# A change to a kernel

A Trainium2 kernel in raw Bass. Each change is traced through the code before it is run; then its result is given, and at the end why.

## The inputs

The reference program's inputs, by name, type and shape:

~~~text
L0_attn_x: float32 [32, 256, 128]
L0_attn_w_qkv: float32 [384, 128]
L0_attn_b_qkv: float32 [384]
L0_attn_w1_write: float32 [64, 128]
L0_attn_w2_write: float32 [64, 128]
L0_attn_w1_read: float32 [64, 128]
L0_attn_w2_read: float32 [64, 128]
L0_attn_w_out: float32 [128, 128]
L0_attn_b_out: float32 [128]
L0_attn_decay_logits: float32 [16]
L0_attn_bias_scale: float32 [16]
L0_ffn_Wg: float32 [128, 8]
L0_ffn_W1: float32 [8, 128, 256]
L0_ffn_W2: float32 [8, 128, 256]
L0_ffn_W3: float32 [8, 256, 128]
L0_c: float32 [32, 128]
L0_wmod: float32 [128, 768]
~~~

## The kernel

This version passes the check below. Parts that the changes do not touch are left out, as marked.

~~~python
import concourse.bass as bass
from concourse import mybir
from contextlib import ExitStack
fp32 = mybir.dt.float32
f32r = mybir.dt.float32r
bf16 = mybir.dt.bfloat16
i32 = mybir.dt.int32
u32 = mybir.dt.uint32
ALU = mybir.AluOpType
ACT = mybir.ActivationFunctionType
AX = mybir.AxisListType
P = 128
NB, T, D = 32, 256, 128
H, DH, PD = 16, 8, 4
NT = T // P
E, HF = 8, 256
NS, NM, NR = 6, 14, 6
COMP_K = ((0, 3, 0), (3, 2, 1), (5, 1, 2))
COMP_Q = ((0, 3, 0), (3, 2, 0), (5, 1, 0))
CAP = NB * T + P
ROW = D + 2
TILES = 136
RING = 8
XROWS = E * CAP + 8 * P
YROWS = 2 * NB * T + 16 * P
NV = NM + NR
RAW0 = NS * NM
TOP = NS * NV
SCALE = float(DH) ** -0.5
EPS = 1e-5
MASK = -1e30
class Signal:
    def __init__(self, sem, per):
        self.sem, self.per = sem, per
def wait(eng, signal, batch, k=None):
    value = batch * signal.per + (signal.per if k is None else k)
    if not isinstance(value, int) or value > 0:
        eng.wait_ge(signal.sem, value)
# ... lines 39 to 52 stand in the diff
    return slice(start, start + count) if isinstance(start, int) else bass.ds(start, count)
def one(batch):
    return span(batch, 1)
def live(batch):
    return not isinstance(batch, int) or 0 <= batch < NB
def before(n, b):
    bank, m = JOBS[n][3], n
    while True:
        m -= 1
        if m < 0:
            m, b = len(JOBS) - 1, b - 1
        if JOBS[m][3] == bank and live(b + JOBS[m][2]):
            return JOBS[m][1], b + JOBS[m][2]
        if isinstance(b, int) and b < -5:
            return None
def iterations(engine, body):
    for b in range(-4, 4):
        body(b, b % 2)
    with engine.Fori(2, NB // 2 - 2) as i:
        body(i * 2, 0)
        body(i * 2 + 1, 1)
# ... lines 74 to 80 stand in the diff
        def sb(stack, name, shape, dt=fp32):
            return stack.enter_context(nc.sbuf_tensor(name, shape, dt))
        held = []
        def sem(name):
            held.append(nc.alloc_semaphore(name=name))
            return held[-1]
        def release(mark):
            with nc.Block() as block:
                @block.gpsimd
                def _(pool):
                    nc.clear_and_free_semaphores(held[mark:])
            del held[mark:]
        def signal(name, per=1):
            return Signal(sem(name), per)
        x_all = sb(whole, "x_all", [P, NB * NT * D])
        run = sb(whole, "run", [P, E], bf16)
        onesb = sb(whole, "onesb", [P, P], bf16)
        ecol = sb(whole, "ecol", [P, E])
        tile_no = sb(whole, "tile_no", [1, TILES])
        pads = sb(whole, "pads", [P, 16, ROW])
        xg = nc.dram_tensor("xg", (XROWS, ROW), fp32).ap()
        yab = nc.dram_tensor("yab", (YROWS, D), fp32).ap()
        kq_rows = [nc.dram_tensor(f"kq_rows{n}", (2, TOP, H, T), bf16).ap() for n in range(2)]
        mod_rows = nc.dram_tensor("mod_rows", (NB, 3 * D), fp32).ap()
        mod = sb(whole, "mod", [P, 6, NB])
        ident = sb(whole, "ident", [P, P])
        mod_stored, zeros_stored = sem("mod_stored"), sem("zeros_stored")
        attention = whole.enter_context(ExitStack())
        a = lambda name, shape, dt=fp32: sb(attention, name, shape, dt)
        w_proj = a("w_proj", [P, 640])
        w_outT = a("w_outT", [P, P])
        bias_kq = a("bias_kq", [P, 2])
# ... lines 113 to 132 left out
def setup(nc, stack, sem, sb, v):
    x, mod, ident = v["x"], v["mod"], v["ident"]
    w_proj, decay = v["w_proj"], v["decay"]
    with stack:
# ... lines 137 to 165 left out
        with nc.Block() as block:
# ... lines 167 to 177 left out
            def _(pool):
# ... lines 179 to 217 left out
                for n in range(2):
                    for kq, half in ((0, 1), (1, 0)):
                        main = v["kq_rows"][n][kq, 0:RAW0].rearrange("(s r) h t -> r h s t", s=NS)[DH:NM]
# ... lines 221 to 331 left out
def attend(nc, whole, stack, sb, sem, signal, v):
# ... lines 333 to 337 left out
    with stack.enter_context(ExitStack()):
# ... lines 339 to 360 left out
        st1 = a("st1", [P, NT, 6]); mv1 = a("mv1", [P, NT, 2]); ve1 = a("ve1", [P, NT]); rs1 = a("rs1", [P, NT])
        st2 = a("st2", [P, NT, 6]); mv2 = a("mv2", [P, NT, 2]); ve2 = a("ve2", [P, NT]); rs2 = a("rs2", [P, NT])
        xhat = a("xhat", [P, NT, D])
# ... lines 364 to 375 left out
        attnT = a("attnT", [P, T])
# ... lines 377 to 391 left out
        ready = {j: signal("ready_" + j) for _, j, _, _ in JOBS}
        used = {j: signal("used_" + j) for _, j, _, _ in JOBS}
        sp_settled, dve_settled, pool_settled, init = sem("sp_settled"), sem("dve_settled"), sem("pool_settled"), sem("init")
        stats, var, rstd, normed = signal("stats", 2), signal("var"), signal("rstd"), signal("normed")
        stats2, var2, rstd2, normed2 = signal("stats2", 2), signal("var2"), signal("rstd2"), signal("normed2")
        norm_step, norm_step2 = signal("norm_step", 2), signal("norm_step2", 3)
# ... lines 398 to 403 left out
        rows_loaded = [signal(f"rows_loaded{n}", 48) for n in range(2)]
        pre_ready, maxed = signal("pre_ready", 8), signal("maxed", 8)
# ... lines 406 to 428 left out
        with nc.Block() as block:
            @block.sync
            def _(sp):
                def hold(signal, batch, k=None):
                    wait(sp, signal, batch, k)
                    settle(sp, sp_settled)
                def mod_rows(jb, par):
                    hold(staged, jb - 2)
                    sp.dma_start(mod_row[par][:].rearrange("p m d -> p (m d)"),
                                 v["mod_rows"][one(jb), 0:2 * D].broadcast_to([P, 2 * D])).then_inc(mod_loaded[par].sem, 16)
                def slots(par, kq, rows):
                    if rows == "raw":
                        return kq_rows[par][kq, RAW0:TOP].rearrange("(s r) h t -> (r h) s t", s=NS)
                    main = kq_rows[par][kq, 0:RAW0].rearrange("(s r) h t -> r h s t", s=NS)
                    main = main[0:DH] if rows == "dims" else main[DH:NM]
                    return main.rearrange("r h s t -> (r h) s t")
                def spread(dst, parts, kq, done):
                    for s0, count, part in COMP_K if kq == 0 else COMP_Q:
                        src = parts[:, part:part + 1].broadcast_to([parts.shape[0], count, parts.shape[2]]) if kq == 0 else parts[:, 0:count]
                        sp.dma_start(dst[:, s0:s0 + count], src).then_inc(done, 16)
                def store_dims(jb, par):
                    hold(dim_low, jb)
                    for kq in range(2):
                        spread(slots(par, kq, "dims"), dim_part[:, :, kq], kq, dims_stored.sem)
                def store_lines(jb, par):
                    hold(line_low, jb)
                    for kq in range(2):
                        half = slice(kq * P, kq * P + P)
                        spread(slots(par, kq, "raw"), line_part[:, :, kq * T:(kq + 1) * T], kq, lines_stored.sem)
                        spread(slots(par, kq, "decayed")[:, :, half], line_part[:, :, 2 * T + kq * P:2 * T + (kq + 1) * P], kq, lines_stored.sem)
                def load_rows(jb, par, half):
                    heads = slice(8 * half, 8 * half + 8)
                    hold(dims_stored, jb)
                    hold(lines_stored, jb)
                    hold(sc_ready, jb - 2, 4 * half + 4)
                    hold(inc_ready, jb - 2, 4 * half + 4)
                    hold(pre_ready, jb - 2, 4 * half + 4)
                    done = rows_loaded[half].sem
                    sp.dma_start(KT[par][0:TOP, heads, :], kq_rows[par][0, :, heads, :]).then_inc(done, 16)
                    sp.dma_start(QF[par][0:RAW0, heads, :], kq_rows[par][1, 0:RAW0, heads, :]).then_inc(done, 16)
                    sp.dma_start(QI[par][RAW0:TOP, heads, :], kq_rows[par][1, RAW0:TOP, heads, :]).then_inc(done, 16)
                def load_peaks(jb, par, half):
                    hold(used[f"max{half}"], jb)
                    sp.dma_start(QF[par][TOP:TOP + 3, 8 * half:8 * half + 8, :], peakT[half][:]).then_inc(peak_loaded[half].sem, 16)
                def body(b, par):
                    if live(b + 1):
                        load_rows(b + 1, 1 - par, 1)
                    if live(b):
                        load_peaks(b, par, 1)
                    if live(b + 2):
                        store_lines(b + 2, par)
                        load_rows(b + 2, par, 0)
                    if live(b + 1):
                        load_peaks(b + 1, 1 - par, 0)
                    if live(b - 1):
                        mod_rows(b - 1, 1 - par)
                    if live(b + 3):
                        store_dims(b + 3, 1 - par)
                sp.wait_ge(v["mod_stored"], 16)
                sp.wait_ge(v["zeros_stored"], 16 * 4)
                sp.wait_ge(init, 2)
                iterations(sp, body)
            @block.tensor
            def _(pe):
                def incidences(b, par, p):
                    if p % 4 == 0:
                        wait(pe, rows_loaded[p // 4], b)
                    wait(pe, weighed, b, p)
                    for n in range(2):
                        h = 2 * p + n
                        for t in range(NT):
                            blk = slice(t * P, (t + 1) * P)
                            last = nc.tensor.matmul(inc[:, n, t, :], KT[par][:, h, blk], QI[par][:, h, blk],
                                                    start=True, stop=True)
                    last.then_inc(inc_ready.sem, 1)
                def scores(b, par, p):
                    wait(pe, exped, b, p)
                    if p % 4 == 0:
                        wait(pe, peak_loaded[p // 4], b)
                    for n in range(2):
                        h = 2 * p + n
                        nc.tensor.matmul(sc[:, n, 0:T], KT[par][:, h, 0:P], QF[par][:, h, :], start=True, stop=False)
                        nc.tensor.matmul(sc[:, n, T:3 * P], KT[par][:, h, P:T], QF[par][:, h, P:T], start=False, stop=False)
                        last = nc.tensor.matmul(diagonal(sc, n), causal[:], identb[:].unsqueeze(1).broadcast_to([P, 2, P]),
                                                start=False, stop=True)
                    last.then_inc(sc_ready.sem, 1)
                def prescores(b, par, p):
                    if p % 4 == 0:
                        wait(pe, rows_loaded[p // 4], b)
                    wait(pe, maxed, b, p)
                    for n in range(2):
                        h = 2 * p + n
                        nc.tensor.matmul(pre[:, n, 0:P], QF[par][0:TOP, h, 0:P], KT[par][0:TOP, h, 0:P], start=True, stop=False)
                        nc.tensor.matmul(pre[:, n, P:3 * P], QF[par][0:TOP, h, P:T], KT[par][0:TOP, h, :], start=False, stop=False)
                        last = nc.tensor.matmul(diagonal(pre, n), identb[:], causal[:].unsqueeze(1).broadcast_to([P, 2, P]),
                                                start=False, stop=True)
                    last.then_inc(pre_ready.sem, 1)
                def values_out(b, par, p):
                    if p == 0:
                        wait(pe, used["v"], b)
                    if p % 4 == 0:
                        wait(pe, head_out, b, p // 4)
# ... lines 531 to 539 left out
                def job(n, b, par):
# ... lines 541 to 547 left out
                    if name == "norm":
                        wait(pe, normed, jb)
                        for t in range(NT):
                            last = nc.tensor.transpose(B[:, t * P:(t + 1) * P], xhat[:, t, :], ident[:])
                    elif name == "kq":
                        wait(pe, used["norm"], jb)
# ... lines 554 to 556 left out
                    elif name[:-1] == "line" and name != "lineT":
                        t = int(name[-1])
                        wait(pe, used["norm"], jb)
                        nc.tensor.matmul(B[:, 64:256], hT[par][:, 1 + t * P:1 + (t + 1) * P], w_proj[:, 448:640], start=True, stop=True)
                        last = nc.tensor.matmul(B[:, 0:64], hT[par][:, t * P:(t + 1) * P], w_proj[:, 384:448], start=True, stop=True)
                    elif name == "lineT":
# ... lines 563 to 566 left out
                    elif name == "v":
                        wait(pe, used["norm"], jb)
# ... lines 569 to 583 left out
                    elif name == "attnT":
                        wait(pe, used["head1"], jb)
                        for t in range(NT):
                            last = nc.tensor.transpose(B[:, t * P:(t + 1) * P], attn[:, t, :], ident[:])
                    elif name == "out":
                        wait(pe, used["attnT"], jb)
                        last = nc.tensor.matmul(B[:, 0:T], w_outT[:], attnT[:], start=True, stop=True)
                    elif name == "res":
                        wait(pe, used["out"], jb)
                        for t in range(NT):
                            last = nc.tensor.transpose(B[:, t * P:(t + 1) * P], yT[:, t * P:(t + 1) * P], ident[:])
                    elif name == "norm2":
                        wait(pe, staged, jb)
                        for t in range(NT):
                            last = nc.tensor.transpose(B[:, t * P:(t + 1) * P], stage[par][:, t, 0, 0:D], ident[:])
                    elif name == "rank":
                        wait(pe, hot_added, jb)
                        wait(pe, run_added, jb - 1)
                        nc.tensor.matmul(B[:, 0:NT * E], trib[:], hot_sum[:].rearrange("p t e -> p (t e)"),
                                         start=True, stop=False)
                        nc.tensor.matmul(B[:, E:2 * E], onesb[:], hot_sum[:, 0, :], start=False, stop=False)
                        last = nc.tensor.matmul(B[:, 0:NT * E].rearrange("p (t e) -> p t e", t=NT), onesb[:],
                                                run[:].unsqueeze(1).broadcast_to([P, NT, E]), start=False, stop=True)
                    elif name == "route":
                        wait(pe, used["norm2"], jb)
                        for t in range(NT):
                            last = nc.tensor.matmul(B[:, t * E:(t + 1) * E], h2T[:, t * P:(t + 1) * P], v["wg_sb"][:],
                                                    start=True, stop=True)
                    last.then_inc(ready[name].sem, 1)
                def body(b, par):
                    for p in range(8):
                        if p == 0 and live(b) and not live(b - 1):
                            incidences(b, par, 0)
                        if live(b):
                            scores(b, par, p)
                        if p < 7 and live(b):
                            incidences(b, par, p + 1)
                        if p == 7 and live(b) and live(b + 1):
                            incidences(b + 1, 1 - par, 0)
                        small = [n for n, (slot, name, off, bk) in enumerate(JOBS) if slot == p]
                        for n in small[:1]:
# ... lines 625 to 631 stand in the diff
                            values_out(b, par, p - 1)
                        if p == 0 and live(b - 1):
                            values_out(b - 1, 1 - par, 7)
                        for n in small[2:]:
                            job(n, b, par)
                pe.wait_ge(init, 2)
                iterations(pe, body)
            @block.vector
            def _(dve):
                def body(b, par):
                    for p in range(8):
                        if p == 0 and live(b) and not live(b - 1):
                            weigh(b, 0)
                        if live(b):
                            wait(dve, sc_ready, b, p + 1)
                            wait(dve, weighed, b, p + 1)
                            diag = sc[:, :, 0:512].rearrange("p n (t k) -> p n t k", t=2)[:, :, :, 0:P]
                            nc.vector.tensor_tensor(diag, diag, tt[p % 2][:], ALU.add).then_inc(added.sem, 1)
                        if p < 7 and live(b):
                            weigh(b, p + 1)
                        if p == 7 and live(b) and live(b + 1):
                            weigh(b + 1, 0)
                        pb, pp = prescore(b, p)
                        if live(pb):
                            half, i = pp // 4, 2 * (pp % 4)
                            wait(dve, pre_ready, pb, pp + 1)
                            nc.vector.reduce_max(peak[half][:, i:i + 2, :],
                                                 pre[:, :, 0:3 * P].rearrange("p n (g k) -> p n g k", g=3), AX.X)\
                              .then_inc(maxed.sem, 1)
                            if pp % 4 == 3:
                                split_peaks(pb, half)
                        extras(b, par, p)
                def weigh(b, p):
                    wait(dve, inc_ready, b, p + 1)
                    wait(dve, added, b, p - 1)
                    nc.vector.tensor_tensor(
                        tt[p % 2][:], inc[:], decay[:, 2 * p:2 * p + 2, :].unsqueeze(2).broadcast_to([P, 2, NT, P]),
                        ALU.mult).then_inc(weighed.sem, 1)
                def split_peaks(jb, half):
                    wait(dve, maxed, jb, 4 * half + 4)
                    q = peak_q[:].rearrange("p t h -> p h t")
                    nc.vector.tensor_tensor(q, peak[half][:, :, 0:2], peak[half][:, :, 0:3:2], ALU.max).then_inc(peak_step.sem, 1)
                    wait(dve, peak_step, jb, 4 * half + 1)
                    wait(dve, ready[f"max{half}"], jb - 1)
                    part = peak_part[half]
                    nc.vector.tensor_scalar(part[:, :, 0, :], peak_q[:], -1.0, None, ALU.mult).then_inc(peak_step.sem, 1)
                    wait(dve, peak_step, jb, 4 * half + 2)
                    nc.vector.scalar_tensor_tensor(out=peak_rest[:, 0], in0=peak_q[:], scalar=-1.0, in1=part[:, :, 0, :],
                                                   op0=ALU.mult, op1=ALU.subtract).then_inc(peak_step.sem, 1)
                    wait(dve, peak_step, jb, 4 * half + 3)
                    nc.vector.tensor_copy(part[:, :, 1, :], peak_rest[:, 0]).then_inc(peak_step.sem, 1)
                    wait(dve, peak_step, jb, 4 * half + 4)
                    nc.vector.tensor_tensor(part[:, :, 2, :], peak_rest[:, 0], part[:, :, 1, :], ALU.subtract).then_inc(peak_split.sem, 1)
                def first_stats(jb):
                    wait(dve, normed, jb - 1)
                    settle(dve, dve_settled)
                    for t in range(NT):
                        nc.vector.bn_stats(st1[:, t, :], x_all[:, span(jb * T + t * D, D)]).then_inc(stats.sem, 1)
                    wait(dve, stats, jb, 2)
                    wait(dve, rstd, jb - 1)
                    settle(dve, dve_settled)
                    for t in range(NT):
# ... lines 694 to 700 stand in the diff
                        wait(dve, used["route"], jb)
                        settle(dve, dve_settled)
                        for t in range(NT):
                            last = nc.vector.max(top[:, t, :], lg[:, t, :])
                        last.then_inc(route_step.sem, 1)
                        wait(dve, route_step, jb, 1)
                        settle(dve, dve_settled)
                        for t in range(NT):
                            last = nc.vector.max_index(topi[:, t, :], top[:, t, :], lg[:, t, :])
                        last.then_inc(route_step.sem, 1)
                        wait(dve, gap_exp, jb - 1)
                        nc.vector.tensor_tensor(gap[:], top[:, :, 1], top[:, :, 0], ALU.subtract).then_inc(gapped.sem, 1)
                        wait(dve, route_step, jb, 2)
                        nc.vector.tensor_copy(topf[:], topi[:]).then_inc(route_step.sem, 1)
                    if p == 1 and live(b - 1):
                        heads_norm(b - 1, 1)
                    if p == 1 and live(b - 3):
                        jb = b - 3
                        wait(dve, route_step, jb, 3)
                        nc.vector.tensor_tensor(
                            hot[:], v["iota8"][:].unsqueeze(1).unsqueeze(1).broadcast_to([P, NT, 2, E]),
                            topf[:, :, 0:2].unsqueeze(3).broadcast_to([P, NT, 2, E]), ALU.is_equal)\
                          .then_inc(route_step.sem, 1)
                        wait(dve, route_step, jb, 4)
                        wait(dve, run_added, jb - 1)
                        wait(dve, ready["rank"], jb - 1)
                        nc.vector.tensor_tensor(hot_sum[:], hot[:, :, 0, :], hot[:, :, 1, :], ALU.add)\
                          .then_inc(hot_added.sem, 1)
                    if p == 3 and live(b - 3):
                        jb, mine = b - 3, stage[1 - par]
                        wait(dve, ready["rank"], jb)
                        B = bank[BANK["rank"]]
                        nc.vector.tensor_tensor(slot_at[:], B[:, 0:NT * E].rearrange("p (t e) -> p t e", t=NT),
                                                v["ebase"][:].unsqueeze(1).broadcast_to([P, NT, E]), ALU.add)\
                          .then_inc(used["rank"].sem, 1)
                        wait(dve, hot_added, jb)
                        nc.vector.tensor_tensor(run[:], run[:], hot_sum[:, 0, :], ALU.add).then_inc(route_step.sem, 1)
                        wait(dve, used["rank"], jb)
                        nc.vector.tensor_tensor(slot_pick[:], hot[:],
                                                slot_at[:].unsqueeze(2).broadcast_to([P, NT, 2, E]), ALU.mult)\
                          .then_inc(route_step.sem, 1)
                        wait(dve, route_step, jb, 5)
                        nc.vector.tensor_tensor(run[:], run[:], hot_sum[:, 1, :], ALU.add).then_inc(run_added.sem, 1)
                        wait(dve, route_step, jb, 6)
                        nc.vector.reduce_sum(slot_f[:].rearrange("p t k -> p (t k)"),
                                             slot_pick[:].rearrange("p t k e -> p (t k) e"), AX.X)\
                          .then_inc(route_step.sem, 1)
                        wait(dve, gap_exp, jb)
                        nc.vector.tensor_scalar(eg1[:], egap[:], 1.0, None, ALU.add).then_inc(route_step.sem, 1)
                        wait(dve, route_step, jb, 7)
                        wait(dve, scattered, jb - 1)
                        nc.vector.tensor_copy(slot_i[:], slot_f[:]).then_inc(slots_ready.sem, 1)
                        wait(dve, route_step, jb, 8)
                        nc.vector.reciprocal(mine[:, :, 0, D + 1], eg1[:]).then_inc(route_step.sem, 1)
# ... lines 755 to 761 stand in the diff
                        wait(dve, ready["res"], jb)
                        xs = x_all[:, span(jb * T, T)]
                        nc.vector.tensor_tensor(xs, bank[BANK["res"]][:, 0:T], xs, ALU.add).then_inc(used["res"].sem, 1)
                        wait(dve, used["res"], jb)
                        wait(dve, normed2, jb - 1)
                        settle(dve, dve_settled)
                        for t in range(NT):
                            nc.vector.bn_stats(st2[:, t, :], x_all[:, span(jb * T + t * D, D)]).then_inc(stats2.sem, 1)
                        wait(dve, stats2, jb, 2)
                        wait(dve, rstd2, jb - 1)
                        settle(dve, dve_settled)
# ... lines 773 to 779 stand in the diff
                        nc.vector.reduce_sum(norm_sq[:], square[:].rearrange("p k c h -> p k h c"), AX.X).then_inc(sums.sem, 1)
                        wait(dve, sums, jb)
                        wait(dve, logged, jb - 1)
                        nc.vector.tensor_scalar(norm_half[:], norm_sq[:], 1e-24, -0.5, ALU.max, ALU.mult)
                        nc.vector.tensor_scalar(norm_sq[:], norm_sq[:], 1e-24, None, ALU.max).then_inc(clamped.sem, 1)
                    if p == 7 and live(b - 2):
                        jb = b - 2
                        wait(dve, ready["route"], jb)
                        wait(dve, route_step, jb - 1, 2)
                        B = bank[BANK["route"]]
                        nc.vector.tensor_copy(lg[:], B[:, 0:NT * E].rearrange("p (t e) -> p t e", t=NT))\
                          .then_inc(used["route"].sem, 1)
                def heads_norm(jb, half):
                    wait(dve, ready[f"head{half}"], jb)
                    wait(dve, used[f"head{1 - half}"], jb if half else jb - 1)
                    B = bank[BANK[f"head{half}"]][:, :].rearrange("p (t q r) -> p t q r", t=NT, r=32)
                    nc.vector.reciprocal(rden[:], B[:, :, :, DH]).then_inc(recip.sem, 1)
                    wait(dve, recip, jb, half + 1)
                    if half == 0:
                        wait(dve, ready["attnT"], jb - 1)
                    nc.vector.tensor_tensor(
                        attn[:, :, 64 * half:64 * half + 64].rearrange("p t (q d) -> p t q d", d=DH), B[:, :, :, 0:DH],
                        rden[:].unsqueeze(3).broadcast_to([P, NT, 8, DH]), ALU.mult).then_inc(used[f"head{half}"].sem, 1)
                nc.vector.memset(three_halves[:], 1.5)
                for n in range(2):
                    nc.vector.memset(QF[n][:], 0.0)
                    nc.vector.memset(QI[n][:], 0.0)
                    nc.vector.memset(KT[n][96:P], 1.0)
                    nc.vector.memset(VP[n][:], 0.0)
                    last = nc.vector.memset(hT[n][:, 0:1], 0.0)
                last.then_inc(init, 1)
                dve.wait_ge(init, 1)
# ... lines 812 to 817 left out
            def _(act):
                def evacuate(name, jb, par):
                    B = bank[BANK[name]]
                    wait(act, ready[name], jb)
                    done = used[name].sem
                    if name == "norm":
                        wait(act, ready["v"], jb - 2)
                        nc.scalar.activation(hT[par][:, 1:T + 1], B[:, 0:T], ACT.Identity, bias=mod[:, 0, one(jb)],
                                             scale=mod[:, 1, one(jb)]).then_inc(done, 1)
                    elif name == "kq":
# ... lines 828 to 832 left out
                        wait(act, used["kq"], jb)
                        wait(act, dims_stored, jb - 1)
                        nc.scalar.activation(dim_part[:, 0], dim_val[:], ACT.Copy).then_inc(dim_high.sem, 1)
                    elif name == "lineT":
# ... lines 837 to 849 left out
                        wait(act, peak_loaded[half], jb - 1)
                        nc.scalar.activation(peakT[half][:], B[0:24, 0:T], ACT.Copy).then_inc(done, 1)
                    elif name == "attnT":
                        nc.scalar.activation(attnT[:], B[:, 0:T], ACT.Copy).then_inc(done, 1)
                    elif name == "out":
                        wait(act, ready["res"], jb - 1)
                        nc.scalar.activation(yT[:], B[:, 0:T], ACT.Identity, bias=v["gate_bias"][:, one(jb)],
                                             scale=mod[:, 2, one(jb)]).then_inc(done, 1)
                    elif name == "norm2":
                        wait(act, ready["route"], jb - 1)
                        nc.scalar.activation(h2T[:], B[:, 0:T], ACT.Copy).then_inc(done, 1)
                def exponentials(b, p):
                    wait(act, added, b, p + 1)
                    wait(act, pv_ready, b, p - 1)
                    nc.scalar.activation(PT[p % 2][:], sc[:, :, 0:3 * P], ACT.Exp).then_inc(exped.sem, 1)
                def heads_out(jb, half):
                    wait(act, pv_ready, jb, 4 * half + 4)
                    wait(act, ready[f"head{1 - half}"], jb if half else jb - 1)
                    nc.scalar.activation(headT[:], pv[:, :, :].rearrange("p q t -> p (q t)"),
                                         ACT.Copy).then_inc(head_out.sem, 1)
                def body(b, par):
                    for p in range(8):
                        if live(b):
                            exponentials(b, p)
                        small = [(name, off) for slot, name, off, bk in JOBS if slot == p and live(b + off)]
                        for name, off in small:
                            if name[:-1] != "head" and name not in ("res", "route", "rank"):
                                evacuate(name, b + off, (par + off) % 2)
                        if p == 0 and live(b - 1):
                            heads_out(b - 1, 1)
                        if p == 4 and live(b):
                            heads_out(b, 0)
# ... lines 882 to 899 stand in the diff
                            wait(act, newton_step, b + 2)
                            nc.scalar.activation(root[:], norm_ln[:], ACT.Exp, scale=-0.5).then_inc(rooted.sem, 1)
                        if p == 2 and live(b - 3):
                            wait(act, gapped, b - 3)
                            wait(act, probs, b - 4)
                            nc.scalar.activation(egap[:], gap[:], ACT.Exp).then_inc(gap_exp.sem, 1)
                act.wait_ge(init, 2)
                iterations(act, body)
            @block.gpsimd
# ... lines 909 to 941 stand in the diff
                    nc.gpsimd.tensor_scalar(ve[:], mv[:, :, 1], EPS, None, ALU.add).then_inc(stepped.sem, 1)
                    wait(pool, stepped, jb, 1)
                    wait(pool, last_read, jb - 1)
                    nc.gpsimd.tensor_tensor(rs[:], ve[:], v["neg_half"][:], ALU.pow).then_inc(done.sem, 1)
                def normalise(jb, rstd, mv, rs, xhat, stepped, done, read):
                    each = [P, NT, D]
                    wait(pool, read, jb - 1)
                    nc.gpsimd.tensor_tensor(xhat[:], x_all[:, span(jb * T, T)].rearrange("p (t d) -> p t d", t=NT),
                                            mv[:, :, 0:1].broadcast_to(each), ALU.subtract).then_inc(stepped.sem, 1)
                    wait(pool, rstd, jb)
                    wait(pool, stepped, jb, 2)
                    nc.gpsimd.tensor_tensor(xhat[:], xhat[:], rs[:].unsqueeze(2).broadcast_to(each), ALU.mult)\
                      .then_inc(done.sem, 1)
                def modulate(jb, par):
                    each = [P, NT, D]
                    wait(pool, normed2, jb)
                    wait(pool, mod_loaded[par], jb, 16 - 8 * par)
                    nc.gpsimd.tensor_tensor(xhat2[:], xhat2[:], mod_row[par][:, 1:2, :].broadcast_to(each), ALU.mult)\
                      .then_inc(norm_step2.sem, 1)
                    wait(pool, scattered, jb - 2)
                    wait(pool, ready["norm2"], jb - 2)
                    nc.gpsimd.tensor_copy(stage[par][:, :, :, D].bitcast(i32), v["ids"][:, one(jb)].rearrange("p b t k -> p (b t) k"))
                    wait(pool, norm_step2, jb, 3)
                    nc.gpsimd.tensor_tensor(stage[par][:, :, :, 0:D], xhat2[:].unsqueeze(2).broadcast_to([P, NT, 2, D]),
                                            mod_row[par][:, 0:1, :].unsqueeze(1).broadcast_to([P, NT, 2, D]), ALU.add)\
                      .then_inc(staged.sem, 1)
                def scatter(jb, par):
                    wait(pool, staged, jb)
                    wait(pool, slots_ready, jb)
                    wait(pool, probs, jb)
                    settle(pool, pool_settled)
                    for t in range(NT):
# ... lines 974 to 977 left out
                def crosses(jb):
                    wait(pool, used["line1"], jb)
                    wait(pool, crossed, jb - 1)
                    settle(pool, pool_settled)
                    for n in range(2):
                        k2 = slice(NT * n, NT * n + NT)
                        p1 = lines[:, n].rearrange("p t (i h) -> p t i h", h=H)
                        p2 = lines[:, 2 + n].rearrange("p t (j h) -> p t j h", h=H)
                        for t in range(NT):
                            last = nc.gpsimd.tensor_tensor(
                                outer[:, NT * n + t].rearrange("p (i j) h -> p i j h", i=PD),
                                p1[:, t].unsqueeze(2).broadcast_to([P, PD, PD, H]), p2[:, t].unsqueeze(1).broadcast_to([P, PD, PD, H]),
                                ALU.mult)
                    last.then_inc(outered.sem, 1)
                    wait(pool, outered, jb)
                    wait(pool, squares, jb - 1)
                    wait(pool, line_turn, jb - 1)
                    by_kind = outer[:].rearrange("p (k t) f h -> p k t f h", k=2)
                    nc.gpsimd.tensor_tensor(cross_first, by_kind[:, :, :, 1:4, :], by_kind[:, :, :, 4:13:4, :], ALU.subtract)
                    for r, (f0, f1) in enumerate(((11, 14), (13, 7), (6, 9))):
                        last = nc.gpsimd.tensor_tensor(cross_last[:, :, :, r, :], by_kind[:, :, :, f0, :], by_kind[:, :, :, f1, :], ALU.subtract)
                    last.then_inc(crossed.sem, 1)
                def line_values(jb):
                    wait(pool, rooted, jb)
                    a0, a1 = newton
                    nc.gpsimd.tensor_tensor(a0[:], root[:], root[:], ALU.mult).then_inc(newton_step.sem, 1)
                    wait(pool, newton_step, jb, 1)
                    nc.gpsimd.tensor_tensor(a1[:], a0[:], norm_half[:], ALU.mult).then_inc(newton_step.sem, 1)
                    wait(pool, newton_step, jb, 2)
                    nc.gpsimd.tensor_tensor(a0[:], a1[:], three_halves[:].unsqueeze(2).broadcast_to([P, KT2, H]), ALU.add)\
                      .then_inc(newton_step.sem, 1)
                    wait(pool, newton_step, jb, 3)
                    nc.gpsimd.tensor_tensor(a1[:], a0[:], root[:], ALU.mult).then_inc(newton_step.sem, 1)
                    wait(pool, newton_step, jb, 4)
                    nc.gpsimd.tensor_tensor(a0[:], a1[:], v["line_scale"][:], ALU.mult).then_inc(newton_step.sem, 1)
                    wait(pool, newton_step, jb, 5)
                    wait(pool, ready["lineT"], jb - 1)
                    nc.gpsimd.tensor_tensor(line_tok[:].rearrange("p (k t) r h -> p k t r h", k=2),
                                            cross_all.rearrange("p k t (r h) -> p k t r h", h=H),
                                            a0[:].rearrange("p (k t) h -> p k t h", k=2).unsqueeze(3).broadcast_to([P, 2, NT, 6, H]), ALU.mult)\
                      .then_inc(line_turn.sem, 1)
                def decayed(jb):
                    wait(pool, used["lineT"], jb)
                    nc.gpsimd.tensor_tensor(
                        line_val[:, 2 * T:3 * T].rearrange("p (n k) -> p n k", n=2),
                        line_val[:, 0:2 * T].rearrange("p (n k) -> p n k", n=4)[:, 0:4:3, :],
                        v["line_decay"][:], ALU.mult).then_inc(line_decayed.sem, 1)
# ... lines 1025 to 1311 left out
~~~

## The check

Each version is built for the chip and then run in the instruction-level simulator with its race detector on. The run must end, and the outputs must be finite and agree with the reference within bounds. A version can fail by a data race, a semaphore race, a deadlock, NaN or inf, wrong values, a read of memory that it has not written, or a refusal by the build. The simulator fills memory that was never written with NaN and refuses most reads of bytes that still belong to an earlier tile. The race detector takes semaphore waits and drains, with what follows from them, as order. Queue order serves between TensorE's matmuls and transposes, except in the row-tile case below; on another engine it does not order a compute instruction's write after an earlier compute instruction's read, whatever the distance. It also counts as data races, when nothing orders them, two engines on one PSUM bank and 32-partition quadrant, reads included; two matmuls from different row tiles of one tiling mode into one bank and quadrant; and two Pool instructions in which different Q7 cores both read or both write the same 16 partitions, the cores being counted from each operand's start partition. A wait on an engine's compute instruction covers its earlier compute instructions. Most reads of SBUF or PSUM bytes last written under another tensor's name are refused, padding included.

## Change 1, to the kernel above

~~~diff
--- before.py
+++ after.py
@@ -39,14 +39,14 @@
 def settle(eng, settled):
     eng.sem_inc(settled, 1)
 JOBS = [
-    (0, "v", 1, 0),
-    (1, "max1", 0, 0), (1, "head1", -1, 1),
-    (2, "norm", 3, 0), (2, "rank", -3, 1), (2, "lineT", 2, 0),
-    (3, "line0", 3, 0), (3, "attnT", -1, 1), (3, "norm2", -2, 0),
-    (4, "line1", 3, 0), (4, "out", -1, 1),
-    (5, "max0", 1, 1), (5, "kq", 3, 0), (5, "head0", 0, 1),
-    (6, "res", -1, 0),
-    (7, "route", -2, 0),
+    (0, "v", 1, 1), (0, "norm", 3, 0),
+    (1, "line0", 3, 0), (1, "head1", -1, 1),
+    (2, "max1", 0, 0), (2, "rank", -3, 1), (2, "line1", 3, 0),
+    (3, "kq", 3, 0), (3, "attnT", -1, 1), (3, "norm2", -2, 0),
+    (4, "out", -1, 1),
+    (5, "head0", 0, 1),
+    (6, "max0", 1, 1), (6, "res", -1, 0),
+    (7, "lineT", 3, 1), (7, "route", -2, 0),
 ]
 BANK = {name: bank for _, name, _, bank in JOBS}
 def span(start, count):
@@ -74,7 +74,7 @@
     for b in range(NB - 4, NB + 4):
         body(b, b % 2)
 def prescore(b, p):
-    return (b, p + 7) if p < 1 else (b + 1, p - 1)
+    return (b, p + 6) if p < 2 else (b + 1, p - 2)
 def build(nc, x, w_qkv, b_qkv, w1_write, w2_write, w1_read, w2_read, w_out, b_out,
           decay_logits, bias_scale, Wg, W1, W2, W3, c, wmod, out):
     with ExitStack() as whole:
@@ -625,7 +625,7 @@
                             job(n, b, par)
                         pb, pp = prescore(b, p)
                         if live(pb):
-                            prescores(pb, par if p < 1 else 1 - par, pp)
+                            prescores(pb, par if p < 2 else 1 - par, pp)
                         for n in small[1:2]:
                             job(n, b, par)
                         if p > 0 and live(b):
@@ -694,7 +694,7 @@
                         last = nc.vector.bn_aggr(mv1[:, t, :], st1[:, t, :])
                     last.then_inc(var.sem, 1)
                 def extras(b, par, p):
-                    if p == 3 and live(b + 4):
+                    if p == 5 and live(b + 4):
                         first_stats(b + 4)
                     if p == 0 and live(b - 3):
                         jb = b - 3
@@ -755,7 +755,7 @@
                         wait(dve, route_step, jb, 9)
                         nc.vector.tensor_tensor(mine[:, :, 1, D + 1], mine[:, :, 0, D + 1], egap[:], ALU.mult)\
                           .then_inc(probs.sem, 1)
-                    if p == 6 and live(b):
+                    if p == 5 and live(b):
                         heads_norm(b, 0)
                     if p == 6 and live(b - 1):
                         jb = b - 1
@@ -773,7 +773,7 @@
                         for t in range(NT):
                             last = nc.vector.bn_aggr(mv2[:, t, :], st2[:, t, :])
                         last.then_inc(var2.sem, 1)
-                    if p == 7 and live(b + 3):
+                    if p == 4 and live(b + 3):
                         jb = b + 3
                         wait(dve, squares, jb)
                         wait(dve, newton_step, jb - 1)
@@ -882,18 +882,18 @@
                         if p == 6 and live(b + 3):
                             wait(act, dim_rested, b + 3)
                             nc.scalar.activation(dim_part[:, 1], dim_rest[:], ACT.Copy).then_inc(dim_mid.sem, 1)
-                        if p == 2 and live(b + 2):
+                        if p == 0 and live(b + 2):
                             wait(act, line_decayed, b + 2)
                             wait(act, lines_stored, b + 1)
                             nc.scalar.activation(line_part[:, 0, :], line_val[:], ACT.Copy).then_inc(line_high.sem, 1)
-                        if p == 3 and live(b + 2):
+                        if p == 2 and live(b + 2):
                             wait(act, line_rested, b + 2)
                             nc.scalar.activation(line_part[:, 1, :], line_rest[:], ACT.Copy).then_inc(line_mid.sem, 1)
-                        if p == 6 and live(b + 3):
+                        if p == 4 and live(b + 3):
                             wait(act, crossed, b + 3)
                             wait(act, sums, b + 2)
                             nc.scalar.activation(square[:].rearrange("p (k t) r h -> p k t (r h)", k=2), cross_all, ACT.Square).then_inc(squares.sem, 1)
-                        if p == 7 and live(b + 3):
+                        if p == 5 and live(b + 3):
                             wait(act, clamped, b + 3)
                             nc.scalar.activation(norm_ln[:], norm_sq[:], ACT.Ln).then_inc(logged.sem, 1)
                             wait(act, logged, b + 3)
@@ -909,33 +909,33 @@
             def _(pool):
                 def body(b, par):
                     for p in range(8):
-                        if p == 5 and live(b + 4):
-                            inverse_std(b + 4, var, mv1, ve1, norm_step, rs1, rstd, normed)
-                            normalise(b + 4, rstd, mv1, rs1, xhat, norm_step, normed, ready["norm"])
                         if p == 0 and live(b + 2):
-                            line_values(b + 2)
+                            decayed(b + 2)
                         if p == 0 and live(b - 2):
                             inverse_std(b - 2, var2, mv2, ve2, norm_step2, rs2, rstd2, normed2)
                             normalise(b - 2, rstd2, mv2, rs2, xhat2, norm_step2, normed2, staged)
                             modulate(b - 2, par)
-                        if p == 2 and live(b + 2):
-                            decayed(b + 2)
-                        if p == 2 and live(b + 2):
+                        if p == 1 and live(b + 2):
                             wait(pool, line_high, b + 2)
                             nc.gpsimd.tensor_tensor(line_rest[:], line_val[:], line_part[:, 0, :], ALU.subtract).then_inc(line_rested.sem, 1)
-                        if p == 3 and live(b + 2):
+                        if p == 2 and live(b + 2):
                             wait(pool, line_mid, b + 2)
                             nc.gpsimd.tensor_tensor(line_part[:, 2, :], line_rest[:], line_part[:, 1, :], ALU.subtract).then_inc(line_low.sem, 1)
+                        if p == 3 and live(b + 3):
+                            crosses(b + 3)
                         if p == 4 and live(b - 3):
                             scatter(b - 3, 1 - par)
                         if p == 5 and live(b + 3):
-                            crosses(b + 3)
-                        if p == 6 and live(b + 3):
                             wait(pool, dim_high, b + 3)
                             nc.gpsimd.tensor_tensor(dim_rest[:], dim_val[:], dim_part[:, 0], ALU.subtract).then_inc(dim_rested.sem, 1)
+                        if p == 6 and live(b + 3):
+                            line_values(b + 3)
                         if p == 7 and live(b + 3):
                             wait(pool, dim_mid, b + 3)
                             nc.gpsimd.tensor_tensor(dim_part[:, 2], dim_rest[:], dim_part[:, 1], ALU.subtract).then_inc(dim_low.sem, 1)
+                        if p == 7 and live(b + 4):
+                            inverse_std(b + 4, var, mv1, ve1, norm_step, rs1, rstd, normed)
+                            normalise(b + 4, rstd, mv1, rs1, xhat, norm_step, normed, ready["norm"])
                 def inverse_std(jb, var, mv, ve, stepped, rs, done, last_read):
                     wait(pool, var, jb)
                     settle(pool, pool_settled)
~~~

### Trace

**Step 1. The hunks.**
- JOBS: the slots of the small PE jobs move. `lineT` goes from slot 2, offset 2, bank 0 to slot 7, offset 3, bank 1. `v` goes to bank 1. Also moved are `norm`, `line0`, `line1`, `kq`, `max0` and `max1`. BANK follows.
- `prescore`: lag 2 instead of 1 (`pre`, `peak`, `maxed`). PE picks the parity by `p < 2`.
- DVE: `first_stats` p3 to p5 (st1, mv1), `heads_norm(b, 0)` p6 to p5, the norm_sq block p7 to p4.
- ACT: line_high p2 to p0, line_mid p3 to p2, squares p6 to p4, Ln/Exp p7 to p5.
- Pool: `decayed` p0, line_rest p1, line_low p2, `crosses` p3, dim_rest p5, `line_values(b + 3)` p6, first normalisation p7.

**Step 2. Does the bank order still match issue order?** PE issues small[:1], the prescores, small[1:2], `values_out`, then small[2:]. The JOBS order within a slot is therefore kept. Bank 0 runs norm, line0, max1, line1, kq, norm2, res, route. Bank 1 runs v, head1, rank, attnT, out, head0, max0, lineT. `before` walks JOBS backwards on the same bank, so it gives the true predecessor. At b=30, `v` (batch 31) skips lineT, because 29+3=32 is not live, and finds max0(30). Lines 541 to 547, where `job` uses the result, are left out.

**Step 3. Can `hT` be overwritten early?** norm(b+3) writes the parity that v(b+1) reads, now in the same slot 0. ACT holds `wait(act, ready["v"], jb - 2)`, which is v(b+1). PE issues `v` before `norm`, so the wait can be met. kq and line of b+1 ran two bodies earlier on PE, and ready v covers them.

**Step 4. The prescore lag.** For b=0, body -1 runs pp 0 to 5 at p2 to p7, and body 0 runs pp 6 and 7 at p0 and p1. pp 0 needs rows_loaded[0] of batch 0, from SP body -2: `store_lines(0)` then `load_rows(0, par, 0)`. dims_stored(0) comes from body -3, where kq(0) sits in slot 3 and dim_low at Pool p7. pp 4 at p6 needs rows_loaded[1], issued first in SP body -1. The parity `par if p < 2 else 1 - par` fits. At b=31, p0 and p1 finish pp 6 and 7, and batch 32 is not live.

Overwrite of QF/KT: `hold(pre_ready, jb - 2, 4 * half + 4)` still stands before each load. The half-1 load of b+2 in body b+1 waits for all eight prescores of b.

**Step 5. Peaks.** split_peaks(b+1, 0) runs at DVE p5, and PE max0 is first at p6. split_peaks(b, 1) runs at p1, and max1 is first at p2. Scores at p4 wait peak_loaded[1], which follows ACT's max1 evacuation at p2; scores(b, 0) wait on max0 from the previous body. Is the shared `peak_rest` read in the last split operation safe from the other half's write? DVE later waits sc_ready(b, 8), issued by PE after max0, itself after the peak_split read; between half 1 at p1 and half 0 at p5, max1 at p2 and the later score waits do the same. max0's own waits are in left-out lines, but scores also need its loaded peaks.

**Step 6. The line chain, by hand in body b for batch b+3.** line0 is at PE p1 after ACT evacuates norm at p0. line1 is in small[2:] of p2, after max1 and `values_out(b, 1)`. ACT at p2 evacuates max1 before line1, so line1's bank wait can be met. Pool p3 `crosses` waits used line1. ACT p4 takes squares after crossed. DVE p4 waits squares, ACT p5 waits clamped, Pool p6 waits rooted, and PE p7 lineT comes after line_turn. Each producer lies at an earlier slot, or, for squares, in ACT p4, which needs only the diagonal add that DVE issues before its p4 extras. ACT p4's `heads_out(b, 0)` needs `values_out(b, 3)`, and PE p4 depends on ACT p3's exp and used attnT. No circle here.

**Step 7. The line chain across the body edge.** ACT p7 evacuates lineT(b+3). In the next body, Pool p0 `decayed` waits used lineT of that batch, and ACT p0 line_high waits line_decayed. Pool p1 waits line_high, ACT p2 waits line_rested, Pool p2 waits line_mid, and SP stores after line_low. The ACT wait `lines_stored, b + 1` refers to SP body b-1, which needs only max1 slot 2 and line_low of that body. Pool reaches p0 after its p7 items: dim_mid from ACT p6, and var(b+3) from DVE p5 of the previous body. All of these are earlier.

**Step 8. Overwrites in that chain.** For `line_val`, ACT's line_mid wait on line_rested precedes the next lineT evacuation at p7, and line_rested follows line_high. `line_part` is held by lines_stored. For `cross_all`, `crosses` waits `squares` and `line_turn` of jb-1. For `norm_half` and `norm_sq`, DVE waits newton_step jb-1, which implies rooted and logged. `root` waits newton_step b+2. For the newton temporaries, the crosses wait on line_turn(b+2) precedes line_values(b+3). `line_tok` waits ready lineT jb-1. `lines` is guarded, if at all, in left-out evacuation lines; crosses(b+2) is in Pool p3 of the previous body.

**Step 9. Dims.** kq evacuates at ACT p3 with dims_stored(b+2), from the end of SP body b-1. That SP tail needs max0 at slot 6 and Pool dim_low at p7 of body b-1, neither depending on body b's p3. Pool p5 needs dim_high, ACT p6 dim_rested, Pool p7 dim_mid. The order closes.

**Step 10. Heads.** head0 is now first at PE p5: head_out from ACT p4, bank predecessor `out`, also ACT p4. DVE `heads_norm(b, 0)` at p5 then frees bank 1 for max0 at p6. Left at p6 in DVE, would max0 have blocked PE? DVE p6 waits on prescore pp 4, which PE issues after max0; the move to p5 avoids that circle. `attn` columns 0:64 wait ready attnT(b-1), slot 3 of the same body.

rank and attnT in bank 1: attnT at PE p3 is small[1:2], after the prescores DVE needs before its rank read at p3. No circle.

**Step 11. First normalisation.** first_stats(b+4) at DVE p5 waits normed(b+3), from Pool p7 of body b-1. Pool p7 waits var, and `ready["norm"]` of b+3, issued at PE p0 of body b. PE norm(b+4) in the next p0 waits normed. The first trip at b=-4 gives stats(0) and normed(0), consumed at b=-3. rs1, ve1 and xhat keep their waits.

**Step 12. Slot 0 of PE.** Bank 1: `v` waits on lineT evacuated by ACT p7. Even if the left-out evacuation of `v` waits on `values_out(b-1, 7)`, PE reaches that after the norm transposes, whose input comes from Pool p7 of the previous body and whose bank is freed by DVE p7 of that body. It closes without ACT progress at p0 beyond exp.

**Step 13. Weighing.** No new operand or buffer appears, and no wait line is removed. The riskiest new access is lineT writing bank 1 a slot after max0 with `line_val` reused across the body edge; line_mid's `wait(act, line_rested, b + 2)` closes `line_val`, and `before` gives the bank order. The left-out evacuation waits remain the residual doubt. The forecast is a pass.

Verdict before the run: it passes the check (chance of passing: 84 in 100).

### Result

The version failed with a semaphore race.

~~~text
SemaphoreRace: SP (I-378) increments semaphore 169:rows_loaded1 from 48 to 64 and is not ordered after PE (I-1009)'s wait for it >= 48, which can be met by SP (I-333) (incremented it to 16), SP (I-334) (incremented it to 32), SP (I-335) (incremented it to 48) and also by SP (I-334) (incremented it to 32), SP (I-335) (incremented it to 48) and this update: on hardware the wait may pass after either.
~~~

## Trying a fix

SP's three half-1 loads of batch 0 (I-333 to I-335) bring `rows_loaded1` to 48; I-378 adds batch 1's first 16 and may meet PE's wait (I-1009). For batch 1 the `jb - 2` holds ask for nothing. Before, `kq` in slot 5 followed prescore 4, so `dim_low` carried that PE wait to `store_dims(2)`, ahead of I-378. Moving `kq` to slot 3, with prescore 4 at slot 6, cut this. `max0` also precedes prescore 4. SP must know I-333 to I-335 complete, or PE's wait passed, before I-378. A hold in `store_dims` serves this. Later batches' counts are covered by `sc_ready` of `jb - 2`.

~~~diff
--- before.py
+++ after.py
@@ -449,4 +449,5 @@
                 def store_dims(jb, par):
                     hold(dim_low, jb)
+                    hold(rows_loaded[1], jb - 2)
                     for kq in range(2):
                         spread(slots(par, kq, "dims"), dim_part[:, :, kq], kq, dims_stored.sem)
~~~

`store_dims(2)` now waits for `rows_loaded1` at 48, so I-378 comes after the increments that PE's wait counted, and each dims store follows the half-1 reads of its DRAM buffer. SP issued those loads at the start of the same body, so the hold adds no circle; values at or below zero are skipped. The doubt left is a second fault in the moved line chain or in left-out evacuation waits. Chance of passing: 76 in 100.

The patched version passed the check.

The pass confirms that the added hold removes the semaphore race; the patched version was not run on a chip. This is a cure: the next half-1 increment now follows the increments PE counted. No message named an overwrite of `kq_rows`. `load_rows` could instead hold `rows_loaded[half]` of `jb - 1`.

## Why change 1 failed

The message names the missing order, after PE's wait. For DMA increments such as these, the rule is that an increment that a wait did not count must be ordered after that wait or after the increments it counted. What protected the load before was an order that no line stated: the place of `kq` behind the prescore in PE's queue. The Trainium skill's DMA page reports stale data when two DMAs in flight share a semaphore.

The trace in hindsight. Step 4 went wrong. It listed pp 4 at p6 and said of `hold(pre_ready, jb - 2, 4 * half + 4)` that it "still stands before each load". It treated the hold only as protection against overwriting QF/KT and assumed it was active. With jb = 1 and half = 1 its value is -8 + 8 = 0, and `wait` skips an integer value that is not positive.

Nor did the step ask whether batch 1's increments could help meet batch 0's count. Before that load SP still passes `hold(dims_stored, jb)` and `hold(lines_stored, jb)`, which wait only for its own DMAs.

Step 9 walked the dims chain but tested it only for a circle, not for what `dim_low` had told SP about PE. Step 13's "no wait line is removed" was true yet insufficient: moving a job removed an order that no line stated. The patched version states one in its place, after the increments instead of after PE's wait.

To carry over. When a job or a prescore lag moves and successive batches of DMAs share one semaphore, evaluate each load's holds for the first batches and find what orders the next batch's increment after the previous batch's first wait, or after the increments that wait counted.
